# Four-layer image network with qkv mixing, table gathers and block Fourier filters

A Trainium2 kernel in Tile, and a series of changes to it. Each change is traced through the code, then its result is given.

`run` drives two streams of Python generators, "a" for layers 0, 1 and 3 and "b" for first statistics, patch weights and layer 2; `advance` starts a layer only when the entries it needs are in `done`, and each yielded number is added to that stream's clock in `at`. Each stream takes PSUM banks from its own pool and SBUF pools from its own side, while `const`, `dram` and `stat` are shared. In `layer2`, `boxes` computes indices, weights `w4` and reciprocals `den` for a piece, `gather` fetches table rows into `V` by indirect DMA, and `add` combines one `V` late, after the next `V` has been requested. Tile orders reads and writes by their order in the code, and pool "b2" gives `w4` and `den` two slots each. The first multiply of `add` is held to its place by `keep_in_program_order`.

## The inputs

The reference program's inputs, by name, type and shape:

~~~text
x: float32 [4, 48, 256, 256]
L0_conv_w_hidden: float32 [288, 48, 1, 1]
L0_conv_b_hidden: float32 [288]
L0_conv_w_dw: float32 [288, 1, 3, 3]
L0_conv_b_dw: float32 [288]
L0_conv_gamma: float32 [96]
L0_conv_beta: float32 [96]
L0_conv_w_out: float32 [48, 96, 1, 1]
L0_conv_b_out: float32 [48]
L1_conv_w_in: float32 [288, 48]
L1_conv_w_dw: float32 [288, 1, 3, 3]
L1_conv_fft_mask: float32 [288, 1, 1, 8, 5]
L1_conv_w_out: float32 [48, 144]
L2_conv_w1_off: float32 [48, 48, 3, 3]
L2_conv_b1_off: float32 [48]
L2_conv_w2_off: float32 [4, 48, 1, 1]
L2_conv_b2_off: float32 [4]
L2_conv_w1_mod: float32 [48, 48, 3, 3]
L2_conv_b1_mod: float32 [48]
L2_conv_w2_mod: float32 [48, 48, 1, 1]
L2_conv_b2_mod: float32 [48]
L3_conv_w_in: float32 [192, 48]
L3_conv_w_dw: float32 [192, 1, 3, 3]
L3_conv_fft_w: float32 [48, 1, 1, 8, 5]
L3_conv_w_out: float32 [48, 96]
~~~

## The kernel

This version passes the check below. Parts that the changes do not touch are left out, as marked.

~~~python
from contextlib import ExitStack
import numpy as np
import concourse.bass as bass
import concourse.tile as tile
from concourse import mybir
F32 = mybir.dt.float32
I32 = mybir.dt.int32
AF = mybir.ActivationFunctionType
ALU = mybir.AluOpType
AX = mybir.AxisListType
PSUM = bass.MemoryType.PSUM
DRAM = bass.MemoryType.DRAM
C = 48
HW = 65536
SP = 2048
NS = 16
CP = 2 * C
PW = 258
PHW = PW * PW + 4
NG = 72
GROUPS = [c + 144 * h for g in range(NG) for h in range(2) for c in (2 * g, 2 * g + 1)]
YW = 17
YC = 33 * YW
Y0 = YW + 1
YL = Y0 + 4 * YC + Y0
AROUND = [
# ... lines 27 to 29 left out
NH = 52
def _frequencies():
    own = [(0, 0), (0, 4), (4, 0), (4, 4)]
    pairs = [(u, v) for v in (1, 2, 3) for u in range(8)]
    pairs += [(u, v) for v in (0, 4) for u in (1, 2, 3)]
    return own, pairs
def _waves(f):
    n1, n2 = np.meshgrid(np.arange(8), np.arange(8), indexing="ij")
    t = 2 * np.pi * ((f[0] * n1 + f[1] * n2) % 8) / 8
    return np.cos(t), np.sin(t)
def constants():
# ... lines 41 to 45 left out
    for k in range(2):
        px = slice(64 * k, 64 * k + 64)
        for i, f in enumerate(every):
            r, w = 34 * k + i, (1 if f in own else 2) / 64
            f1[px, r] = cos[f]
            a1[r, px] = w * cos[f]
# ... lines 52 to 62 left out
    for j, (f, even) in enumerate(at):
        wave = (cos if even else sin)[f].reshape(8, 8) * (1 if f in own else np.sqrt(2)) / 8
        for k in range(2):
            block = np.zeros((8, 16))
# ... lines 67 to 69 left out
            if f in own or v in (1, 2, 3):
                pick[5 * u + v, 64 * k + j] = 1
            else:
                pick[5 * u + v, 64 * k + j] = pick[5 * (8 - u) + v, 64 * k + j] = 0.5
    sel = np.zeros((CP, 4, 112))
    tapsel = np.zeros((112, 4, 106))
    for g in range(4):
        for p in range(112 if g < 3 else 96):
            if g < 3:
                tap, ch = 3 * (p // 48) + g, p % 48
            else:
                tap, ch = 6 + p // 32, 16 + p % 32
            tapsel[p, g, 96 + tap] = 1
# ... lines 83 to 104 left out
    for r in range(8):
        for c in range(16):
            for t in range(9):
                shift[t, edge[r + t // 3, c + t % 3], 16 * r + c] = 1
    at128 = np.arange(128)[:, None]
    down = np.zeros((128, 2, 2, 129))
    along = np.zeros((128, 2, 256))
    for a in range(2):
        for h in range(2):
            down[:, h, a] = 128 * a + at128 <= 128 * h + np.arange(129)[None]
        along[:, a] = 128 * a + at128 <= np.arange(256)[None]
    px = at128 + 128 * np.arange(512)[None]
    centre = np.stack([(px % 256 + 0.5) / 256 * 2 - 1, (px // 256 + 0.5) / 256 * 2 - 1], 1)
    got = {
# ... lines 119 to 131 left out
class Net:
    def __init__(self, ctx, tc, a, out):
        self.tc, self.nc, self.a, self.out = tc, tc.nc, a, out
        self.nimage = a["x"].shape[0] // C
        self.banks = {
            f: ctx.enter_context(tc.tile_pool(name="ps" + f, bufs=n, space=PSUM)) for f, n in (("a", 5), ("b", 2))
        }
        self.stream = "a"
        self.const = ctx.enter_context(tc.tile_pool(name="const", bufs=1))
        self.dram = ctx.enter_context(tc.tile_pool(name="dram", bufs=1, space=DRAM))
        self.stat = ctx.enter_context(tc.tile_pool(name="stat", bufs=2))
# ... lines 143 to 150 left out
        self.eps = self.const.tile([128, 1], F32, name="eps")
        nc.vector.memset(self.eps[:], 1e-5)
        self.zero = self.const.tile([CP, PW + 4], F32, name="zero")
        nc.vector.memset(self.zero[:], 0.0)
    def nm(self, s):
        self.n += 1
        return f"{s}_{self.n}"
    def load(self, name, shape, pool=None):
        t = (pool or self.const).tile(shape, F32, name=name + "_sb", tag=name + "_sb")
        self.nc.sync.dma_start(t[:], self.a[name])
        return t
    def bank(self):
        return self.banks[self.stream].tile([128, 512], F32, name=self.nm("ps"), tag="ps")
    def pool(self, name, bufs):
        return self.tc.tile_pool(name=self.nm(name), bufs=bufs, side="left" if self.stream == "a" else "right")
    def statistics(self, chunks):
        nc = self.nc
        mv = self.stat.tile([CP, 2], F32, name=self.nm("mv"), tag="mv")
        nc.vector.bn_aggr(mv[:], chunks)
        mr = self.stat.tile([CP, 2], F32, name=self.nm("mr"), tag="mr", bufs=8)
        ps = self.bank()
        nc.tensor.matmul(ps[:CP, 0:1], self.group[:], mv[:, 0:1], start=True, stop=True)
        nc.vector.tensor_copy(mr[:, 0:1], ps[:CP, 0:1])
        d = self.stat.tile([CP, 2], F32, name=self.nm("gd"), tag="gd")
        nc.vector.tensor_sub(d[:, 0:1], mv[:, 0:1], mr[:, 0:1])
        nc.vector.scalar_tensor_tensor(d[:, 1:2], d[:, 0:1], d[:, 0:1], mv[:, 1:2], ALU.mult, ALU.add)
        ps = self.bank()
        nc.tensor.matmul(ps[:CP, 0:1], self.group[:], d[:, 1:2], start=True, stop=True)
        sd = self.stat.tile([CP, 1], F32, name=self.nm("gs"), tag="gs")
        nc.scalar.activation(sd[:], ps[:CP, 0:1], AF.Sqrt, bias=self.eps[:CP, :])
        nc.vector.reciprocal(mr[:, 1:2], sd[:])
        return mr
    def rows(self, x, r0, n):
        return x[:, PW * (r0 + 1) : PW * (r0 + 1 + n)].rearrange("p (r c) -> p r c", c=PW)
    def load_rows(self, t, x, r0, n):
        for h in range(2):
            self.nc.sync.dma_start(t[48 * h : 48 * h + 48], self.rows(x, 128 * h + r0, n))
    def store_rows(self, y, t, r0, n):
        for h in range(2):
            self.nc.sync.dma_start(self.rows(y, 128 * h + r0, n), t[48 * h : 48 * h + 48])
    def first_statistics(self, x):
        nc = self.nc
        st = self.stat.tile([CP, 129, 6], F32, name=self.nm("st"), tag="st" + self.stream, bufs=1)
        with self.pool("s0", 3) as pool:
            for s in range(NS // 2):
                xt = pool.tile([CP, 16, PW], F32, name="xt", tag="xt")
                self.load_rows(xt, x, 16 * s, 16)
                for r in range(16):
                    nc.vector.bn_stats(st[:, 16 * s + r, :], xt[:, r, 1:257])
        return self.statistics(st[:, :128, :].rearrange("p a b -> p (a b)"))
    def column_scales(self, mr, pool):
        ps = self.bank()
        for g in range(4):
            self.nc.tensor.matmul(ps[:112, 2 * g : 2 * g + 2], self.sel[:, g, :], mr[:], start=True, stop=True)
        t = pool.tile([112, 4, 2], F32, name=self.nm("ms"), tag="ms")
        self.nc.vector.tensor_copy(t[:].rearrange("p a b -> p (a b)"), ps[:112, 0:8])
        return t
    def columns(self, x, r0, n, pool):
        nc = self.nc
        A = pool.tile([112, n, PW], F32, name=self.nm("A"), tag="A")
        B = pool.tile([106, n, PW], F32, name=self.nm("B"), tag="B")
# ... lines 212 to 220 left out
    def taps(self, AB, pick):
        A, B = AB
        return [pick(A, dx) for dx in range(3)] + [pick(B, 0)]
    def tap_rows(self):
        got = []
        for dx in range(3):
            got += [(0, 48, dx, dx, 0), (48, 48, dx, 3 + dx, 0), (96, 16, dx, 6 + dx, 0)]
            got.append((32 * dx, 32, 3, 6 + dx, 16))
        return got
    def fused_weights(self, w_t, dw_t, n, pool, bias=None):
        nc = self.nc
        wh = pool.tile([112, 4, n], F32, name="wh")
        with self.pool("fw", 1) as sb:
            wd = sb.tile([112, 4, n], F32, name="wd")
            for p, m, g, t, c0 in self.tap_rows():
                nc.sync.dma_start(wh[p : p + m, g, :], w_t[c0 : c0 + m, :])
                nc.sync.dma_start(wd[p : p + m, g, :], dw_t[t : t + 1, :].to_broadcast([m, n]))
            k3 = 96
            if bias is not None:
                b_h, b_d = bias
                nc.sync.dma_start(wh[96:105, 3, :], b_h.to_broadcast([9, n]))
                nc.sync.dma_start(wh[105:106, 3, :], b_d)
                nc.sync.dma_start(wd[96:105, 3, :], dw_t)
# ... lines 244 to 248 left out
    def normalised_weights(self, wb, n, mr, pool, bias=False):
        nc = self.nc
        t = self.column_scales(mr, pool)
        W = pool.tile([112, 4, n], F32, name=self.nm("W"), tag="W")
        md = pool.tile([112, 4], F32, name=self.nm("md"), tag="md")
        nc.vector.scalar_tensor_tensor(md[:], t[:, :, 0], -1.0, t[:, :, 1], ALU.mult, ALU.mult)
        mt = pool.tile([112, 4, 106], F32, name=self.nm("mt"), tag="mt")
        ps = self.bank()
        for g in range(4):
            k = 112 if g < 3 else 96
            nc.vector.tensor_scalar(W[:k, g, :], wb[:k, g, :], t[:k, g, 1:2], None, ALU.mult)
            nc.vector.tensor_scalar(mt[:k, g, :], self.tapsel[:k, g, :], md[:k, g : g + 1], None, ALU.mult)
        for g in range(4):
            k = 112 if g < 3 else 96
            nc.tensor.matmul(ps[:106, :n], mt[:k, g, :], wb[:k, g, :], start=g == 0, stop=g == 3)
        if bias:
            nc.vector.tensor_add(W[96:106, 3, :], ps[96:106, :n], wb[96:106, 3, :])
        else:
            nc.vector.tensor_copy(W[96:106, 3, :], ps[96:106, :n])
        return W
    def filter_mask(self, m_t, channels, pool):
        nc = self.nc
        n = sum(c1 - c0 for c0, c1 in channels)
        mask = pool.tile([128, n], F32, name="mask")
        with self.pool("fm", 1) as sb:
            m = sb.tile([40, n], F32, name="half")
# ... lines 275 to 285 left out
    def layer0(self, x, mr, y):
        nc, a = self.nc, self.a
        st = self.stat.tile([CP, 129, 6], F32, name=self.nm("st"), tag="st" + self.stream, bufs=1)
        with ExitStack() as ctx:
# ... lines 290 to 293 left out
            W = self.normalised_weights(wb, 288, mr, w, bias=True)
            pr = w.tile([96, 2, CP], F32, name="pr")
# ... lines 296 to 298 left out
            aff = w.tile([96, 2], F32, name="aff")
            nc.sync.dma_start(aff[:, 0:1], a["L0_gamma"])
            nc.sync.dma_start(aff[:, 1:2], a["L0_beta"])
            bo = w.tile([CP, 1], F32, name="bo")
# ... lines 303 to 307 left out
            for s in range(32):
                xt = sb.tile([CP, 4, PW], F32, name="xt", tag="xt")
                self.load_rows(xt, x, 4 * s, 4)
                us = []
                for i in range(2):
                    G = self.columns(x, 128 * i + 4 * s, 4, cols)
                    o = sb.tile([128, 8, 96], F32, name="o", tag="o")
                    bs = sb.tile([128, 8, 6], F32, name="bs", tag="bs")
                    both = []
                    for j in range(2):
                        qkv = sb.tile([128, 4, 288], F32, name="qkv", tag="qkv", bufs=4)
# ... lines 319 to 332 left out
                        qs = sb.tile([128, 384], F32, name="qs", tag="qs")
                        nc.scalar.copy(qs[:], q1[:, 0:384])
                        t1 = sb.tile([128, 384], F32, name="t1", tag="t1")
                        t2 = sb.tile([128, 384], F32, name="t2", tag="t2")
# ... lines 337 to 346 left out
                    ln = sb.tile([128, 4, 8], F32, name="ln", tag="ln")
                    mean, diff, var, rstd = (ln[:, q, :] for q in range(4))
                    nc.vector.tensor_add(mean, bs[:, :, 1], bs[:, :, 4])
                    nc.vector.tensor_scalar(mean, mean, 0.5, None, ALU.mult)
                    nc.vector.tensor_sub(diff, bs[:, :, 1], bs[:, :, 4])
                    nc.vector.tensor_mul(diff, diff, diff)
# ... lines 353 to 360 left out
                    u = sb.tile([96, 1024], F32, name="u", tag=f"u{i}", bufs=1)
                    for j in range(2):
                        pt, pv = self.bank(), self.bank()
                        for b in range(4):
                            px = slice(128 * b, 128 * b + 128)
                            nc.tensor.transpose(pt[:96, px], o[:, 4 * j + b, :], self.ident[:])
                            nc.tensor.transpose(pv[:96, px], both[j][:, b, 192:288], self.ident[:])
                        nt = sb.tile([96, 512], F32, name="nt", tag="nt")
                        nc.scalar.activation(nt[:], pt[:96, :], AF.Identity, bias=aff[:, 1:2], scale=aff[:, 0:1])
                        nc.vector.tensor_mul(u[:, 512 * j : 512 * j + 512], nt[:], pv[:96, :])
                    us.append(u)
                    yield 27
                for j in range(2):
                    px = slice(512 * j, 512 * j + 512)
                    pp = self.bank()
                    for i in range(2):
                        nc.tensor.matmul(pp[:CP, :], pr[:, i, :], us[i][:, px], start=i == 0, stop=i == 1)
                    v = xt[:, 2 * j : 2 * j + 2, 1:257]
                    nc.vector.scalar_tensor_tensor(
                        v, pp[:CP, :].rearrange("p (r c) -> p r c", c=256), bo[:], v, ALU.add, ALU.add
                    )
                    for r in range(2):
                        nc.vector.bn_stats(st[:, 4 * s + 2 * j + r, :], v[:, r, :])
                self.store_rows(y, xt, 4 * s, 4)
                yield 7
        return self.statistics(st[:, :128, :].rearrange("p a b -> p (a b)"))
    def patch_weights(self):
        nc, a = self.nc, self.a
        self.cD = self.dram.tile([NG, 128, 4, 128], F32, name="cD")[:]
        self.tD = self.dram.tile([4 * NG, (128 + NH) * 128], F32, name="tD")[:]
        with ExitStack() as ctx:
            w = ctx.enter_context(self.pool("pw", 1))
            sb = ctx.enter_context(self.pool("pb", 2))
            mask = self.filter_mask(a["L1_fft_mask"], [(0, 4 * NG)], w)
            dw = w.tile([9, 4 * NG], F32, name="dw")
            nc.sync.dma_start(dw[:], a["L1_w_dw"])
            for g in range(NG):
                m = sb.tile([128, 4, 128], F32, name="m", tag="m")
                for c in range(4):
                    nc.vector.tensor_scalar(
                        m[:, c, :], self.ri, mask[:, 4 * g + c : 4 * g + c + 1], None, ALU.mult
                    )
                ps = self.bank()
                nc.tensor.matmul(ps[:], self.ri, m[:].rearrange("p c k -> p (c k)"), start=True, stop=True)
                ct = sb.tile([128, 512], F32, name="ct", tag="ct")
                nc.scalar.copy(ct[:], ps[:])
                nc.sync.dma_start(self.cD[g].rearrange("p c k -> p (c k)"), ct[:])
                yield 3
            for q0 in range(0, (128 + NH) * 128, 4608):
                sh = sb.tile([9, 4608], F32, name="sh", tag="sh")
                nc.sync.dma_start(sh[:], a["c_shift"][:, q0 : q0 + 4608])
                for c0 in range(0, 4 * NG, 96):
                    tt = sb.tile([96, 4608], F32, name="tt", tag="tt")
                    for q in range(0, 4608, 512):
                        ps = self.bank()
                        nc.tensor.matmul(ps[:96, :], dw[:, c0 : c0 + 96], sh[:, q : q + 512], start=True, stop=True)
                        if q % 1024:
                            nc.vector.tensor_copy(tt[:, q : q + 512], ps[:96, :])
                        else:
                            nc.scalar.copy(tt[:, q : q + 512], ps[:96, :])
                    nc.sync.dma_start(self.tD[c0 : c0 + 96, q0 : q0 + 4608], tt[:])
                    yield 12
    def layer1(self, x, mr, y):
        nc, a = self.nc, self.a
        hD = self.dram.tile([128, NG, NS, 128], F32, name=self.nm("hD"))[:]
        gD = self.dram.tile([128, NS, NG // 2, 128], F32, name=self.nm("gD"))[:]
        with ExitStack() as ctx:
            w = ctx.enter_context(self.pool("wa", 1))
            sb = ctx.enter_context(self.pool("ba", 2))
            win = w.tile([CP, 576], F32, name="win")
# ... lines 431 to 433 left out
            for s in range(NS):
                xn = sb.tile([CP, 8, PW], F32, name="xn", tag="xn", bufs=1)
                self.load_rows(xn, x, 8 * s, 8)
                xp = sb.tile([CP, 16, 128], F32, name="xp", tag="xp", bufs=1)
# ... lines 438 to 442 left out
                hs = sb.tile([128, 4 * NG, 2, 16], F32, name="hs", tag="hs")
                for b in range(16):
                    for h in range(2):
# ... lines 446 to 449 left out
                        if h:
                            nc.vector.tensor_copy(hs[:, :, h, b], ps[:, :288])
                        else:
                            nc.scalar.copy(hs[:, :, h, b], ps[:, :288])
                nc.sync.dma_start(hD[:, :, s, :], hs[:].rearrange("p (g c) h b -> p g (c h b)", c=4))
                yield 26
        with ExitStack() as ctx:
            w = ctx.enter_context(self.pool("wb", 1))
            sb = ctx.enter_context(self.pool("bb", 2))
            ys = [w.tile([128, YL], F32, name=self.nm("ys")) for _ in range(2)]
# ... lines 460 to 464 left out
            order = lambda t: t.rearrange("p (s h b) -> p s h b", h=2, b=16)
            todo, gt = None, None
            for g in range(NG + 1):
                if g < NG:
                    yt = ys[g % 2]
                    hg = sb.tile([128, NS, 4, 32], F32, name="hg", tag="hg")
                    nc.sync.dma_start(hg[:].rearrange("p s c n -> p s (c n)"), hD[:, g])
                    ct = sb.tile([128, 4, 128], F32, name="ct", tag="ct")
                    nc.sync.dma_start(ct[:], self.cD[g])
                    tt = sb.tile([128, 4, 128], F32, name="tt", tag="tt")
                    ht = sb.tile([NH, 4, 128], F32, name="ht", tag="ht")
# ... lines 476 to 478 left out
                    for c in range(4):
# ... lines 480 to 484 left out
                        if c % 2:
                            nc.vector.tensor_copy(pick(yt, 128, c), order(ps[:]))
                        else:
                            nc.scalar.copy(pick(yt, 128, c), order(ps[:]))
                    yh = sb.tile([NH, YL], F32, name="yh", tag="yh")
# ... lines 490 to 494 left out
                if todo is not None:
                    go, yo, yho, to, ho = todo
                    if go % 2 == 0:
                        gt = sb.tile([128, NS, 4, 32], F32, name="gt", tag="gt")
                    for c in range(2):
# ... lines 500 to 505 left out
                        gl = sb.tile([128, 512], F32, name="gl", tag="gl")
# ... lines 507 to 513 left out
                todo = (g, yt, yh, tt, ht)
                yield 12
        st = self.stat.tile([CP, 129, 6], F32, name=self.nm("st"), tag="st" + self.stream, bufs=1)
        with ExitStack() as ctx:
            w = ctx.enter_context(self.pool("wc", 1))
            sb = ctx.enter_context(self.pool("bc", 2))
            pr = w.tile([96, 3, CP], F32, name="pr")
# ... lines 521 to 524 left out
            for s in range(NS):
                xt = sb.tile([CP, 8, PW], F32, name="xt", tag="xt")
                self.load_rows(xt, x, 8 * s, 8)
                gs = sb.tile([128, 144, 2, 16], F32, name="gs", tag="gs")
                nc.sync.dma_start(gs[:].rearrange("p c h b -> p (c h b)"), gD[:, s].rearrange("p g n -> p (g n)"))
                for j in range(4):
                    pp = self.bank()
                    for q in range(3):
                        pt = self.bank()
                        for b in range(4):
                            if q < 2:
                                of = gs[:, 0:96, q, 4 * j + b]
                            else:
                                of = gs[:, 96:144, :, 4 * j + b].rearrange("p c h -> p (c h)")
                            nc.tensor.transpose(pt[:96, 128 * b : 128 * b + 128], of, self.ident[:])
                        gc = sb.tile([96, 512], F32, name="gc", tag=f"gc{q}")
# ... lines 541 to 546 left out
                self.store_rows(y, xt, 8 * s, 8)
                yield 20
        return self.statistics(st[:, :128, :].rearrange("p a b -> p (a b)"))
    def sums(self, x, mr, table):
        nc, a = self.nc, self.a
        with self.pool("w2", 1) as w, self.pool("t2", 2) as sb:
            down = self.load("c_down", [128, 2, 2, 129], w)
            along = self.load("c_along", [128, 2, 256], w)
            mb = w.tile([128, 2, 48], F32, name="mb", tag="mb")
            for q in range(2):
                wide = w.tile([CP, 128], F32, name="wide", tag="wide")
                nc.vector.tensor_copy(wide[:], mr[:, q : q + 1].to_broadcast([CP, 128]))
                ps = self.bank()
                nc.tensor.matmul(
# ... lines 561 to 564 left out
            for h in range(2):
                S = w.tile([128, 2, 48, 129], F32, name="S", tag="S")
                for c0 in range(0, 48, 4):
                    X = sb.tile([128, 2, 4, 256], F32, name="X", tag="X")
# ... lines 569 to 575 left out
                    for q in range(4):
# ... lines 577 to 588 left out
                        nc.scalar.copy(S[:, :, c, :], ps[:, 0:258].rearrange("p (e y) -> p e y", e=2))
                    yield 13
                for xq in range(4):
                    T = w.tile([128, 64, 2, 48], F32, name="T", tag="T")
                    for c0 in range(0, 48, 4):
# ... lines 594 to 604 left out
                        if (c0 // 4) % 2:
                            nc.vector.tensor_copy(to, of)
                        else:
                            nc.scalar.copy(to, of)
                    nc.sync.dma_start(
                        tv[h, :, 64 * 96 * xq : 64 * 96 * (xq + 1)], T[:].rearrange("p x o c -> p (x o c)")
                    )
                    yield 45
    def layer2(self, x, mr, y, table):
        nc, a = self.nc, self.a
        st = self.stat.tile([CP, 129, 6], F32, name=self.nm("st"), tag="st" + self.stream, bufs=1)
        yield from self.sums(x, mr, table)
        with ExitStack() as ctx:
            w = ctx.enter_context(self.pool("w2", 1))
            cols = ctx.enter_context(self.pool("g2", 1))
            sb = ctx.enter_context(self.pool("b2", 2))
            wb = w.tile([112, 4, 96], F32, name="wb")
            for p0, m, g, t, c0 in self.tap_rows():
                nc.sync.dma_start(wb[p0 : p0 + m, g, :], a["L2_w1"][t, c0 : c0 + m, :])
            W = self.normalised_weights(wb, 96, mr, w)
            b1 = w.tile([96, 1], F32, name="b1")
            nc.sync.dma_start(b1[:], a["L2_b1"])
            w2 = w.tile([96, 52], F32, name="w2")
# ... lines 628 to 630 left out
            b2 = w.tile([128, 52], F32, name="b2")
            nc.sync.dma_start(b2[:], a["L2_b2"].to_broadcast([128, 52]))
            centre = self.load("c_centre", [128, 2, 512], w)
            kk = [112, 112, 112, 106]
            def boxes(s, i):
                G = self.columns(x, 128 * i + 8 * s, 8, cols)
                sc = sb.tile([128, 16, 52], F32, name="sc", tag="sc", bufs=1)
                for h in range(2):
                    p2 = self.banks[self.stream].tile([128, 512], F32, name=self.nm("ps"), tag="p2", bufs=1)
                    for j in (2 * h, 2 * h + 1):
# ... lines 641 to 648 left out
                        hm = sb.tile([96, 512], F32, name="hm", tag="hm")
# ... lines 650 to 655 left out
                    nc.vector.tensor_add(
                        sc[:, 8 * h : 8 * h + 8, :], p2[:, 0:416].rearrange("p (k e) -> p k e", e=52),
                        b2[:].unsqueeze(1).to_broadcast([128, 8, 52]),
                    )
                off = sc[:, :, 0:4].rearrange("p k (d t) -> p d k t", t=2)
                half = sb.tile([128, 2, 16], F32, name="half", tag="half")
# ... lines 662 to 664 left out
                area = sb.tile([128, 16], F32, name="area", tag="area")
# ... lines 666 to 669 left out
                at = sb.tile([128, 2, 2, 16], F32, name="at", tag="at")
# ... lines 671 to 675 left out
                whole = sb.tile([128, 2, 2, 16], I32, name="whole", tag="whole")
                nc.vector.tensor_copy(whole[:], at[:])
                fl = sb.tile([128, 2, 2, 16], F32, name="fl", tag="fl")
                nc.vector.tensor_copy(fl[:], whole[:])
                gt = sb.tile([128, 2, 2, 16], F32, name="gt", tag="gt")
                nc.vector.tensor_tensor(gt[:], fl[:], at[:], ALU.is_gt)
                nc.vector.tensor_sub(fl[:], fl[:], gt[:])
                nc.vector.tensor_scalar(fl[:], fl[:], 254.0, None, ALU.min)
                nc.vector.tensor_sub(at[:], at[:], fl[:])
                nc.vector.tensor_scalar(fl[:, 1, :, :], fl[:, 1, :, :], 256.0, None, ALU.mult)
                idx = sb.tile([128, 4, 16], I32, name="idx", tag="idx")
                for cr in range(4):
                    nc.vector.tensor_add(idx[:, cr, :], fl[:, 1, cr // 2, :], fl[:, 0, cr % 2, :])
                wt = sb.tile([128, 2, 2, 2, 16], F32, name="wt", tag="wt")
                nc.vector.tensor_scalar(wt[:, :, 0, 0, :], at[:, :, 0, :], 1.0, None, ALU.subtract)
                nc.vector.tensor_scalar(wt[:, :, 0, 1, :], at[:, :, 0, :], -1.0, None, ALU.mult)
                nc.vector.tensor_scalar(wt[:, :, 1, 0, :], at[:, :, 1, :], -1.0, 1.0, ALU.mult, ALU.add)
                nc.vector.tensor_copy(wt[:, :, 1, 1, :], at[:, :, 1, :])
                w4 = sb.tile([128, 16, 4, 2, 2], F32, name="w4", tag="w4")
                for cr in range(4):
                    wx = wt[:, 0, cr % 2, :, :].rearrange("p j k -> p k j").unsqueeze(3)
                    wy = wt[:, 1, cr // 2, :, :].rearrange("p j k -> p k j").unsqueeze(2)
                    nc.vector.tensor_mul(
                        w4[:, :, cr, :, :], wx.to_broadcast([128, 16, 2, 2]), wy.to_broadcast([128, 16, 2, 2])
                    )
                den = sb.tile([128, 16, 48], F32, name="den", tag="den")
                nc.vector.tensor_mul(
                    den[:], sc[:, :, 4:52], area[:].unsqueeze(2).to_broadcast([128, 16, 48])
                )
                nc.vector.reciprocal(den[:], den[:])
                return idx, w4, den
            def gather(s, i, got):
                idx, w4, den = got
                for h in range(4):
                    V = sb.tile([128, 4, 16, 48], F32, name="V", tag="V", bufs=3)
                    for k in range(4):
                        for cr in range(4):
                            nc.gpsimd.indirect_dma_start(
                                out=V[:, k, 4 * cr : 4 * cr + 4, :].rearrange("p e c -> p (e c)"),
                                out_offset=None, in_=table,
                                in_offset=bass.IndirectOffsetOnAxis(ap=idx[:, cr, 4 * h + k : 4 * h + k + 1], axis=0),
                            )
                    yield V, h, w4, den
            def add(i, res, V, h, w4, den):
                Vm = V[:].rearrange("p k e c -> p (k e) c")
                wm = w4[:, 4 * h : 4 * h + 4].rearrange("p k c i j -> p (k c i j)")
                self.tc.keep_in_program_order(
                    nc.vector.tensor_mul(Vm, Vm, wm.unsqueeze(2).to_broadcast([128, 64, 48]))
                )
                for n in (8, 4, 2, 1):
                    nc.vector.tensor_add(V[:, :, 0:n, :], V[:, :, 0:n, :], V[:, :, n : 2 * n, :])
                nc.vector.tensor_mul(res[:, 4 * h : 4 * h + 4, i, :], V[:, :, 0, :], den[:, 4 * h : 4 * h + 4, :])
            def finish(s, res):
                xt = sb.tile([CP, 8, PW], F32, name="xt", tag="xt", bufs=1)
                self.load_rows(xt, x, 8 * s, 8)
                for j in range(4):
                    pt = self.bank()
                    for b in range(4):
                        nc.tensor.transpose(
                            pt[:CP, 128 * b : 128 * b + 128],
                            res[:, 4 * j + b, :, :].rearrange("p i c -> p (i c)"), self.ident[:],
                        )
                    v = xt[:, 2 * j : 2 * j + 2, 1:257]
                    nc.vector.tensor_add(v, pt[:CP, :].rearrange("p (r c) -> p r c", c=256), v)
                    for r in range(2):
                        nc.vector.bn_stats(st[:, 8 * s + 2 * j + r, :], v[:, r, :])
                self.store_rows(y, xt, 8 * s, 8)
            pieces = [(s, i) for s in range(NS) for i in range(2)]
            got = boxes(*pieces[0])
            last = None
            for n, (s, i) in enumerate(pieces):
                if i == 0:
                    res = sb.tile([128, 16, 2, 48], F32, name="res", tag="res")
                for V, *rest in gather(s, i, got):
                    if last is not None:
                        add(*last[:2], *last[2:6])
                        if last[6] is not None:
                            finish(last[6], last[1])
                    done = s if i == 1 and rest[0] == 3 else None
                    last = (i, res, V, *rest, done)
                    if rest[0] == 0 and n + 1 < len(pieces):
                        more = boxes(*pieces[n + 1])
                    yield 22
                got = more
            add(*last[:6])
            finish(last[6], last[1])
        return self.statistics(st[:, :128, :].rearrange("p a b -> p (a b)"))
    def layer3(self, x, mr, y):
        nc, a = self.nc, self.a
        with ExitStack() as ctx:
            w = ctx.enter_context(self.pool("w3", 1))
            mask = self.filter_mask(a["L3_fft_w"], [(0, C), (0, C)], w)
            wb = self.fused_weights(a["L3_w_in"], a["L3_w_dw"], 192, w)
            W = self.normalised_weights(wb, 192, mr, w)
            wo = w.tile([96, 48], F32, name="wo")
# ... lines 771 to 774 left out
            for s in range(NS):
                xt = sb.tile([CP, 8, PW], F32, name="xt", tag="xt")
                self.load_rows(xt, x, 8 * s, 8)
                yT = sb.tile([128, 16, 2, 48], F32, name="yT", tag="yT")
                for i in range(2):
                    G = self.columns(x, 128 * i + 8 * s, 8, cols)
                    gate = sb.tile([96, 16, 8, 16], F32, name="gate", tag="gate")
                    for j in range(4):
                        gp = sb.tile([128, 4, 96], F32, name="gp", tag="gp")
                        for h in range(2):
# ... lines 785 to 793 left out
                            gl = sb.tile([128, 2, 96], F32, name="gl", tag="gl")
# ... lines 795 to 802 left out
                        )
                    for h in range(2):
                        ps = self.bank()
                        for b in range(8):
                            nc.tensor.matmul(
                                ps[:, 48 * b : 48 * b + 48], gate[:, 8 * h + b, :, :].rearrange("p r c -> p (r c)"),
                                wo[:], start=True, stop=True,
                            )
                        nc.scalar.copy(
                            yT[:, 8 * h : 8 * h + 8, i, :], ps[:, 0:384].rearrange("p (b c) -> p b c", c=48)
                        )
                    yield 34
                for j in range(4):
                    pf = self.bank()
                    nc.tensor.matmul(
                        pf[:, 0:384], self.rf, yT[:, 4 * j : 4 * j + 4, :, :].rearrange("p b i c -> p (b i c)"),
                        start=True, stop=True,
                    )
                    z = sb.tile([128, 4, 96], F32, name="z", tag="z")
                    nc.vector.tensor_mul(
                        z[:], pf[:, 0:384].rearrange("p (b c) -> p b c", c=96),
                        mask[:].unsqueeze(1).to_broadcast([128, 4, 96]),
                    )
                    po = self.bank()
                    for b in range(4):
                        nc.tensor.matmul(
                            po[:CP, 128 * b : 128 * b + 128], z[:, b, :], self.ri, start=True, stop=True
                        )
                    v = xt[:, :, 1 + 64 * j : 65 + 64 * j].rearrange("p r (b c) -> p b r c", b=4)
                    nc.vector.tensor_add(v, po[:CP, :].rearrange("p (b r c) -> p b r c", b=4, r=8), v)
                for h in range(2):
                    to = y[:, (16 * h + s) * SP : (16 * h + s + 1) * SP].rearrange("p (r c) -> p r c", c=256)
                    nc.sync.dma_start(to, xt[48 * h : 48 * h + 48, :, 1:257])
                yield 16
    def image(self, name):
        t = self.dram.tile([C, PHW], F32, name=name)
        self.nc.sync.dma_start(t[:, 0:PW], self.zero[:C, 0:PW])
        self.nc.sync.dma_start(t[:, 257 * PW : PHW], self.zero[:C, :])
        return t[:]
    def layer(self, n, i):
        if self.mr[i] is None:
            self.mr[i] = self.first_statistics(self.x[i])
        if n == 3:
            y = self.out[i].rearrange("c h w -> c (h w)")
        else:
            y = self.image(f"x{n + 1}_{i}")
        more = []
        if n == 2:
            more = [self.dram.tile([HW, 2 * C], F32, name=f"t{i}")[:]]
        self.mr[i] = yield from getattr(self, f"layer{n}")(self.x[i], self.mr[i], y, *more)
        self.x[i] = y
    def first(self, i):
        self.mr[i] = self.first_statistics(self.x[i])
        yield 75
    def run(self, layers=(0, 1, 2, 3)):
        images = range(self.nimage)
        self.x = [self.a["x"][C * i : C * (i + 1)] for i in images]
        self.mr = [None for i in images]
        a = [(n, i) for i in images for n in (0, 1) if n in layers] + [(3, i) for i in images if 3 in layers]
        b = [("first", i) for i in images]
        b[1:1] = [("weights", 0)] if 1 in layers else []
        b += [(2, i) for i in images if 2 in layers]
        before = {(n, i): ("first", i) for n in layers for i in images}
        for n, i in a + b:
            if n in layers:
                before[n, i] = max([("first", i)] + [(m, i) for m in layers if m < n], key=lambda k: -1 if k[0] == "first" else k[0])
        done, at = {}, {"a": 0.0, "b": 0.0}
        todo = {"a": a, "b": b}
        now = {"a": None, "b": None}
        def advance(f):
            self.stream = f
            if now[f] is None:
                n, i = todo[f][0]
                if n not in ("first", "weights"):
                    need = [before[n, i]] + ([("weights", 0)] if n == 1 else [])
                    if any(k not in done for k in need):
                        return False
                    at[f] = max([at[f]] + [done[k] for k in need])
                now[f] = self.first(i) if n == "first" else self.patch_weights() if n == "weights" else self.layer(n, i)
            try:
                at[f] += next(now[f])
            except StopIteration:
                done[todo[f].pop(0)] = at[f]
                now[f] = None
            return True
        while todo["a"] or todo["b"]:
# ... lines 889 to 891 left out
def padded(x):
    t = np.zeros((x.shape[0] * C, PHW), x.dtype)
    t[:, : PW * PW].reshape(-1, PW, PW)[:, 1:-1, 1:-1] = x.reshape(-1, 256, 256)
    return t
# ... lines 896 to 923 left out
def kernel(**inputs):
# ... lines 925 to 928 left out
    aps = {
        k: nc.dram_tensor(k, v.shape, mybir.dt.from_np(v.dtype), kind="ExternalInput").ap()
        for k, v in arrays.items()
    }
    out = nc.dram_tensor("out", inputs["x"].shape, F32, kind="ExternalOutput").ap()
# ... lines 934 to 938 left out
~~~

## The check

Each version is built for the chip and then run in the instruction-level simulator with its race detector on. The run must end, and the outputs must be finite and agree with the reference within bounds. A version can fail by a data race (a PSUM bank conflict among them), a semaphore race, a deadlock, NaN or inf, wrong values, a read of memory that it has not written, or a refusal by the build. The simulator fills memory that was never written with NaN and refuses most reads of bytes that still belong to an earlier tile. Tile gives a tile its slot at its first write; tiles of one tag take their slots in the order in which the code first writes them, while other ready work may be reordered; a deadlock over slots is found when the kernel is built.

## Change 1, to the kernel above

~~~diff
--- before.py
+++ after.py
@@ -369,7 +369,6 @@
                         nc.scalar.activation(nt[:], pt[:96, :], AF.Identity, bias=aff[:, 1:2], scale=aff[:, 0:1])
                         nc.vector.tensor_mul(u[:, 512 * j : 512 * j + 512], nt[:], pv[:96, :])
                     us.append(u)
-                    yield 27
                 for j in range(2):
                     px = slice(512 * j, 512 * j + 512)
                     pp = self.bank()
@@ -719,9 +718,7 @@
             def add(i, res, V, h, w4, den):
                 Vm = V[:].rearrange("p k e c -> p (k e) c")
                 wm = w4[:, 4 * h : 4 * h + 4].rearrange("p k c i j -> p (k c i j)")
-                self.tc.keep_in_program_order(
-                    nc.vector.tensor_mul(Vm, Vm, wm.unsqueeze(2).to_broadcast([128, 64, 48]))
-                )
+                nc.vector.tensor_mul(Vm, Vm, wm.unsqueeze(2).to_broadcast([128, 64, 48]))
                 for n in (8, 4, 2, 1):
                     nc.vector.tensor_add(V[:, :, 0:n, :], V[:, :, 0:n, :], V[:, :, n : 2 * n, :])
                 nc.vector.tensor_mul(res[:, 4 * h : 4 * h + 4, i, :], V[:, :, 0, :], den[:, 4 * h : 4 * h + 4, :])
@@ -744,6 +741,7 @@
             got = boxes(*pieces[0])
             last = None
             for n, (s, i) in enumerate(pieces):
+                more = boxes(*pieces[n + 1]) if n + 1 < len(pieces) else None
                 if i == 0:
                     res = sb.tile([128, 16, 2, 48], F32, name="res", tag="res")
                 for V, *rest in gather(s, i, got):
@@ -753,8 +751,6 @@
                             finish(last[6], last[1])
                     done = s if i == 1 and rest[0] == 3 else None
                     last = (i, res, V, *rest, done)
-                    if rest[0] == 0 and n + 1 < len(pieces):
-                        more = boxes(*pieces[n + 1])
                     yield 22
                 got = more
             add(*last[:6])
@@ -833,7 +829,7 @@
                 for h in range(2):
                     to = y[:, (16 * h + s) * SP : (16 * h + s + 1) * SP].rearrange("p (r c) -> p r c", c=256)
                     nc.sync.dma_start(to, xt[48 * h : 48 * h + 48, :, 1:257])
-                yield 16
+                yield 84
     def image(self, name):
         t = self.dram.tile([C, PHW], F32, name=name)
         self.nc.sync.dma_start(t[:, 0:PW], self.zero[:C, 0:PW])
~~~

The change calls `boxes` for the next piece before the current piece's `gather`, removes `keep_in_program_order` from the multiply in `add`, drops `yield 27` in `layer0`, and raises the last yield of `layer3` to 84. Two things are to be checked: whether the altered yields leave every cross-stream dependency intact, and whether the previous piece's last `add` can release `w4` and `den` before `boxes` needs their slots.

`advance` builds a layer's generator only when every entry of `need` is in `done`, and `done` is filled only on `StopIteration`. Yielded numbers are added to `at` alone. The altered yields leave the code order within a stream untouched, `us` and `xt` stay in one `layer0` generator, banks come from `self.banks[self.stream]`, and `statistics` writes and last reads the shared `mv`, `gd` and `gs` in one call without a yield. Every reader is therefore still emitted after its writer.

Tags `w4` and `den` have 2 slots. When `boxes` for piece n+1 is emitted at the top, pieces n-1 and n hold them. The last reader of n-1, `add` with `h` 3, comes later in the code, after the first `V` of piece n. That `add` first-writes no tile: its `V` was filled by a gather emitted before this `boxes`, and `res` was first written by the `add` with `i` 0 and `h` 0. Its multiply is no longer tied to program order, so it is ready work that runs while the write of `w4` waits. The multiply ends the use of `w4`, the closing `tensor_mul` that of `den`, one slot of each is freed, and `boxes` proceeds.

Verdict: it passes the check.

Result: the version passed the check.

## Change 2, on top of change 1

~~~diff
--- before.py
+++ after.py
@@ -381,7 +381,7 @@
                     for r in range(2):
                         nc.vector.bn_stats(st[:, 4 * s + 2 * j + r, :], v[:, r, :])
                 self.store_rows(y, xt, 4 * s, 4)
-                yield 7
+                yield 61
         return self.statistics(st[:, :128, :].rearrange("p a b -> p (a b)"))
     def patch_weights(self):
         nc, a = self.nc, self.a
@@ -807,7 +807,6 @@
                         nc.scalar.copy(
                             yT[:, 8 * h : 8 * h + 8, i, :], ps[:, 0:384].rearrange("p (b c) -> p b c", c=48)
                         )
-                    yield 34
                 for j in range(4):
                     pf = self.bank()
                     nc.tensor.matmul(
~~~

The change raises the last yield in `layer0`'s loop from 7 to 61 and removes `yield 34` from `layer3`, so that each emits a whole step between switches. Two things are to be checked: whether `w4` and `den` of the previous piece can be released before the early `boxes` writes theirs, and whether tiles shared by both streams, such as those of `stat`, obtain slots in the new emission order.

`w4` and `den` come from pool "b2" with 2 slots each. As `boxes` for piece n+1 is emitted, pieces n-1 and n occupy them, and the pending `add` of n-1 with `h` 3 is emitted after it. No program-order hold stands on that multiply. Its inputs are ready: `V` was gathered earlier in the code, and `w4` of n-1 was written two `boxes` calls before. It opens no new tile, since `res` was first written by the `add` with `i` 0 and `h` 0. It therefore runs past the waiting write, its closing `tensor_mul` reads `den`, and both slots are released.

In `statistics`, `mv`, `gd` and `gs` are written and last read within one call that has no yield, so no switch of streams falls between. `st` has the tag `"st" + self.stream`, one slot per stream, and is consumed before that stream's next layer. Each image has at most one unread `mr` at a time, and yields do not alter that count against its 8 slots. Inside `layer0` and `layer3` the code order stays as written; only the switching points move.

Verdict: it passes the check.

Result: the version passed the check.

## Change 3, to the kernel above

~~~diff
--- before.py
+++ after.py
@@ -369,7 +369,6 @@
                         nc.scalar.activation(nt[:], pt[:96, :], AF.Identity, bias=aff[:, 1:2], scale=aff[:, 0:1])
                         nc.vector.tensor_mul(u[:, 512 * j : 512 * j + 512], nt[:], pv[:96, :])
                     us.append(u)
-                    yield 27
                 for j in range(2):
                     px = slice(512 * j, 512 * j + 512)
                     pp = self.bank()
@@ -382,7 +381,7 @@
                     for r in range(2):
                         nc.vector.bn_stats(st[:, 4 * s + 2 * j + r, :], v[:, r, :])
                 self.store_rows(y, xt, 4 * s, 4)
-                yield 7
+                yield 61
         return self.statistics(st[:, :128, :].rearrange("p a b -> p (a b)"))
     def patch_weights(self):
         nc, a = self.nc, self.a
@@ -744,6 +743,7 @@
             got = boxes(*pieces[0])
             last = None
             for n, (s, i) in enumerate(pieces):
+                more = boxes(*pieces[n + 1]) if n + 1 < len(pieces) else None
                 if i == 0:
                     res = sb.tile([128, 16, 2, 48], F32, name="res", tag="res")
                 for V, *rest in gather(s, i, got):
@@ -753,8 +753,6 @@
                             finish(last[6], last[1])
                     done = s if i == 1 and rest[0] == 3 else None
                     last = (i, res, V, *rest, done)
-                    if rest[0] == 0 and n + 1 < len(pieces):
-                        more = boxes(*pieces[n + 1])
                     yield 22
                 got = more
             add(*last[:6])
~~~

The change drops `yield 27` in `layer0`, raises its last yield from 7 to 61, and moves the `boxes` call for the next piece to the top of the piece loop in `layer2`. Two things are to be checked: whether both streams' work remains correctly ordered under the new yields, and whether the multiply under `keep_in_program_order` can release `w4` before `boxes` needs its slot.

One step of `layer0` used to yield 27 twice and 7 once, which is 61; now it yields 61 once, after `store_rows`. The clock advances equally per step, the code order inside the stream is the same, and `advance` still starts a layer only when its `need` is in `done`. That place holds.

Tag `w4` has 2 slots in pool "b2". With the call moved, `boxes` for pieces 0 and 1 are both emitted before the first gather and take both. After piece 0's four gathers, the `add` with `h` 3 is still in `last`. At n = 1 `boxes` for piece 2 is emitted next, and its `nc.vector.tensor_mul` into `w4` needs piece 0's slot.

That slot has one reader left, the multiply of the pending `add`, emitted after piece 1's first `V`. `self.tc.keep_in_program_order` keeps it behind the last vector instruction of piece 2's `boxes`, the reciprocal of `den`. The write of piece 2's `den` waits for piece 0's slot, the slot for the closing `tensor_mul` of that `add`, the closing `tensor_mul` for the multiply, and the multiply for the reciprocal, which reads what that write gives. `w4` of piece 0, read by that multiply, is held likewise, so no order of the work completes.

Verdict: it deadlocks.

Result: the version deadlocked.

~~~text
DeadlockException: Deadlock detected!
Tile xt_27998 (needed by I-27999, InstDMACopy from kernel.py::187) is waiting for a slot of tag 'xt' (without tag= or offset=, a tile's tag is its name) of pool 'b2_3856' (bufs=1); all of that tag's slots are held by xt_26403.
Tile den_25719 (needed by I-25720, InstTensorTensor from kernel.py::701) is waiting for a slot of tag 'den' (without tag= or offset=, a tile's tag is its name) of pool 'b2_3856' (bufs=2); all of that tag's slots are held by den_25001, den_25099.
Tile w4_25714 (needed by I-25715, InstTensorTensor from kernel.py::697) is waiting for a slot of tag 'w4' (without tag= or offset=, a tile's tag is its name) of pool 'b2_3856' (bufs=2); all of that tag's slots are held by w4_24996, w4_25094.
[cut]
~~~
